# A change to a kernel

A Trainium2 kernel in raw Bass. Each change is traced through the code before it is run; then its result is given, and at the end why.

## The inputs

The reference program's inputs, by name, type and shape:

~~~text
x: float32 [2, 256, 48, 48]
L0_conv_ln_g: float32 [256]
L0_conv_ln_b: float32 [256]
L0_conv_skip_scale: float32 [1]
L0_conv_proj_W: float32 [256, 256]
L0_conv_proj_b: float32 [256]
L0_conv_in_W: float32 [64, 128]
L0_conv_conv_W: float32 [128, 1, 3, 3]
L0_conv_conv_b: float32 [128]
L0_conv_x_proj_W: float32 [4, 36, 128]
L0_conv_dt_W: float32 [4, 128, 4]
L0_conv_dt_b: float32 [4, 128]
L0_conv_A_logs: float32 [512, 16]
L0_conv_Ds: float32 [512]
L0_conv_onorm_g: float32 [128]
L0_conv_onorm_b: float32 [128]
L0_conv_out_W: float32 [128, 64]
L1_ffn_gate_w: float32 [256, 8]
L1_ffn_gate_b: float32 [8]
L1_ffn_W1: float32 [8, 256, 512]
L1_ffn_b1: float32 [8, 512]
L1_ffn_W2: float32 [8, 512, 256]
L1_ffn_b2: float32 [8, 256]
~~~

## The kernel

This version passes the check below. Parts that the changes do not touch are left out, as marked.

~~~python
import math
from contextlib import ExitStack
import concourse.bass as bass
from concourse import mybir
F32 = mybir.dt.float32
BF16 = mybir.dt.bfloat16
F32R = mybir.dt.float32r
U32 = mybir.dt.uint32
I32 = mybir.dt.int32
ALU = mybir.AluOpType
ACT = mybir.ActivationFunctionType
AX = mybir.AxisListType
B, C, H, W = 2, 256, 48, 48
L = H * W
NT = B * L
BR = 4
U = B * BR
DM = C // BR
D = 128
K = 4
R, N = 4, 16
WC = 768
NCH = L // WC
# ... lines 24 to 30 stand in the diff
HARD = tuple(n for n in range(N) if n not in SOFT + WARM)
NB = WC // 128
FLIP, HEAT = 10, 2
TT = 384
NTT = NT // TT
TPI = L // TT
KB = NT // 128
E, HF = 8, 512
HB = HF // 128
TILES = 2 * NT // 128 + E - 1
FAR = 8192
BROWS = 40
ROUND = 12582912.0
class Space:
    def __init__(self, nc, ctx, tag):
        self.nc, self.ctx, self.tag = nc, ctx, tag
    def sb(self, name, shape, dt=F32):
        return self.ctx.enter_context(self.nc.sbuf_tensor(f"{self.tag}_{name}", shape, dt))
    def ps(self, name, shape, dt=F32):
        return self.ctx.enter_context(self.nc.psum_tensor(f"{self.tag}_{name}", shape, dt))
    def sem(self, name):
        return self.nc.alloc_semaphore(f"{self.tag}_{name}")
def products(pe, out, highs, lows, start, stop):
    (wh, xh), (wl, xl) = highs, lows
    pe.matmul(out, wl, xh, start=start, stop=False)
    pe.matmul(out, wh, xl, start=False, stop=False)
    return pe.matmul(out, wh, xh, start=False, stop=stop)
def setup_phase(nc, P, w, keep):
    with ExitStack() as ctx:
        s = Space(nc, ctx, "setup")
        dt_raw = s.sb("dt_raw", [STACK, K, D])
        x_rows = s.sb("x_rows", [R + 2 * N, K, D])
        conv_taps = s.sb("conv_taps", [128, D, 9])
        in_w2 = s.sb("in_w2", [128, D])
        ds4 = s.sb("ds4", [D, K])
        a_log = s.sb("a_log", [D, K, N])
        a_exp = s.sb("a_exp", [D, K, N])
        sel_f32 = s.sb("sel_f32", [128, N, 128])
        ps_w = s.ps("ps_w", [128, 4, 512])
        loaded, ones_set, ident_set = s.sem("loaded"), s.sem("ones_set"), s.sem("ident_set")
        bc_ps, exp_done, a_done = s.sem("bc_ps"), s.sem("exp_done"), s.sem("a_done")
        pool_set, dt_clear, dt_here, dt_cut = s.sem("pool_set"), s.sem("dt_clear"), s.sem("dt_here"), s.sem("dt_cut")
        loads = []
        loads.append((x_rows[:, :, :], w["x_proj_W"].rearrange("k c d -> c k d")))
        late = [(dt_raw[40:41, :, :], w["dt_b"].rearrange("(a k) d -> a k d", a=1))]
        for r in range(2):
            for at in (32, 96):
                for k in (2 * r, 2 * r + 1):
                    late.append((dt_raw[at + R * r:at + R * r + R, k, :], w["dt_W"][k].rearrange("d r -> r d")))
        for half in range(2):
            loads.append((in_w2[64 * half:64 * half + 64, :], w["in_W"]))
        loads.append((conv_taps[:, :, :], w["conv_W"].rearrange("d a y x -> (a d) (y x)").partition_broadcast(128)))
        loads.append((ds4[:, :], w["Ds"].rearrange("(k d) -> d k", k=K)))
        loads.append((keep["conv_b"][:, :], w["conv_b"].rearrange("(d a) -> d a", a=1)))
        loads.append((keep["onorm_g"][:, :], w["onorm_g"].rearrange("(d a) -> d a", a=1)))
        loads.append((keep["onorm_b"][:, :], w["onorm_b"].rearrange("(d a) -> d a", a=1)))
        loads.append((keep["out_W"][:, :], w["out_W"]))
        loads.append((keep["ln_g"][:, :], w["ln_g"].rearrange("(h p) -> p h", h=2)))
        loads.append((keep["ln_b"][:, :], w["ln_b"].rearrange("(h p) -> p h", h=2)))
        loads.append((keep["proj_b"][:, :], w["proj_b"].rearrange("(h p) -> p h", h=2)))
        loads.append((keep["proj_W"][:, :, :], w["proj_W"].rearrange("(h p) n -> p h n", h=2)))
        loads.append((keep["skip"][:, :], w["skip_scale"].partition_broadcast(64)))
        loads.append((a_log[:, :, :], w["A_logs"].rearrange("(k d) n -> d k n", k=K)))
        n_loads = len(loads)
        block = ctx.enter_context(nc.Block())
        @block.sync
        def _(sp):
            for dst, src in loads:
                sp.dma_start(dst, src, allow_slow_non_contiguous=True).then_inc(loaded, 16)
            sp.wait_ge(dt_clear, 1)
            for dst, src in late:
                sp.dma_start(dst, src, allow_slow_non_contiguous=True).then_inc(dt_here, 16)
        @block.gpsimd
        def _(pool):
            pool.memset(dt_raw[:, :, :], 0.0).then_inc(dt_clear, 1)
            pool.memset(keep["w_bc"][:, :, :], 0.0).then_inc(pool_set, 1)
            pool.memset(keep["ident"][:, :], 0.0).then_inc(ones_set, 1)
            pool.memset(keep["ones_c"][:, :], 1.0 / C).then_inc(pool_set, 1)
            pool.memset(keep["ones_d"][:, :], 1.0 / D).then_inc(pool_set, 1)
            pool.memset(keep["ones"][:, :], 1.0).then_inc(pool_set, 1)
            pool.memset(keep["eps"][:, :], 1e-5).then_inc(pool_set, 1)
            pool.memset(keep["ln_2_20"][:, :], 20 * math.log(2.0))
            pool.memset(sel_f32[:, :, :], 0.0).then_inc(ones_set, 1)
            pool.wait_ge(ones_set, 2)
            pool.affine_select(out=keep["ident"][:, :], in_=keep["ident"][:, :], compare_op=ALU.not_equal,
                               fill=1.0, base=0, pattern=[[-1, 128]], channel_multiplier=1).then_inc(ident_set, 1)
            for part in range(2):
                pool.wait_ge(ident_set, part + 1)
                v = sel_f32[:, :, :]
                pool.affine_select(out=v, in_=v, compare_op=ALU.not_equal, fill=1.0, base=-N * part,
                                   pattern=[[-1, N], [0, 128]], channel_multiplier=1).then_inc(ident_set, 1)
            pool.wait_ge(ident_set, 3)
            pool.tensor_copy(keep["b_sel"][:, :, :], sel_f32[:, :, :])
        @block.tensor
        def _(pe):
            pe.wait_ge(loaded, 16 * n_loads)
            pe.wait_ge(ident_set, 1)
            for k in range(K):
                mm = pe.transpose(ps_w[:, k, 0:R + 2 * N], x_rows[:, k, :], keep["ident"][0:R + 2 * N, 0:R + 2 * N])
            mm.then_inc(bc_ps, 1)
        @block.scalar
        def _(act):
            act.wait_ge(loaded, 16 * n_loads)
            act.activation(a_exp[:, :, :], a_log[:, :, :], ACT.Exp).then_inc(exp_done, 1)
            act.wait_ge(dt_here, 16 * len(late))
            act.activation(keep["w_dt"][:, :, :], dt_raw[:, :, :], ACT.Copy).then_inc(dt_cut, 1)
        @block.vector
# ... lines 138 to 150 stand in the diff
                for k in range(2):
                    d = p + 2 * k
# ... lines 153 to 159 stand in the diff
        s = Space(nc, ctx, tag)
        x = s.sb("x", [128, LN, 2, TT])
        xc = s.sb("xc", [128, LN, 2, TT])
        sq = s.sb("sq", [128, LN, 2, TT])
        sd = s.sb("sd", [128, LN, TT])
        rs = s.sb("rs", [128, LN, TT])
        ps_m = s.ps("ps_m", [128, LN, 512])
        ps_v = ps_m
        came = [s.sem(f"came{i}") for i in range(LN)]
        link = [s.sem(f"link{i}") for i in range(LN)]
        gone = [s.sem(f"gone{i}") for i in range(LN)]
        STEP = 8
        block = ctx.enter_context(nc.Block())
        sv = src.rearrange("b (h p) (i t) -> b i p h t", h=2, t=TT)
        dv = dst.rearrange("b (h p) (i t) -> b i p h t", h=2, t=TT)
        @block.sync
        def _(sp):
            for ln in range(LN):
                sp.sem_inc(link[ln], 1)
                sp.sem_inc(gone[ln], 16)
            with sp.Fori(0, B) as b:
                with sp.Fori(0, TPI // LN) as i:
                    for ln in range(LN):
                        sp.wait_ge(link[ln], b * (STEP * TPI // LN) + i * STEP + 1)
                        sp.dma_start(x[:, ln, :, :], sv[b, i * LN + ln]).then_inc(came[ln], 16)
                    for ln in range(LN):
                        sp.wait_ge(link[ln], b * (STEP * TPI // LN) + i * STEP + STEP + 1)
                        sp.dma_start(dv[b, i * LN + ln], sq[:, ln, :, :]).then_inc(gone[ln], 16)
            for ln in range(LN):
                sp.wait_ge(gone[ln], 16 * (NTT // LN) + 16)
        @block.tensor
        def _(pe):
            with pe.Fori(0, NTT // LN) as i:
                for ln in range(LN):
                    pe.wait_ge(came[ln], i * 16 + 16)
                    for h in range(2):
                        mm = pe.matmul(ps_m[:, ln, 0:TT], keep["ones_c"][:, :], x[:, ln, h, :], start=h == 0, stop=h == 1)
                    mm.then_inc(link[ln], 1)
                for ln in range(LN):
                    pe.wait_ge(link[ln], i * STEP + 4)
                    for h in range(2):
                        mm = pe.matmul(ps_v[:, ln, 0:TT], keep["ones_c"][:, :], sq[:, ln, h, :], start=h == 0, stop=h == 1)
                    mm.then_inc(link[ln], 1)
        @block.vector
        def _(dve):
            with dve.Fori(0, NTT // LN) as i:
                for ln in range(LN):
                    dve.wait_ge(link[ln], i * STEP + 2)
                    mean = ps_m[:, ln, 0:TT].unsqueeze(1).to_broadcast([128, 2, TT])
                    dve.tensor_tensor(xc[:, ln, :, :], x[:, ln, :, :], mean, ALU.subtract).then_inc(link[ln], 1)
                for ln in range(LN):
                    dve.wait_ge(link[ln], i * STEP + 7)
                    inv = rs[:, ln, :].unsqueeze(1).to_broadcast([128, 2, TT])
                    dve.tensor_tensor(xc[:, ln, :, :], xc[:, ln, :, :], inv, ALU.mult).then_inc(link[ln], 1)
# ... lines 214 to 236 left out
def delta_phase(nc, P, keep):
    with ExitStack() as ctx:
# ... lines 239 to 243 left out
        cut = [s.sb(f"cut{i}", [STACK, L], F32R) for i in range(2)]
# ... lines 245 to 247 left out
        ps_a = [s.ps(f"ps_a{i}", [128, PIECE]) for i in range(3)]
        ps_e = [s.ps(f"ps_e{i}", [128, PIECE]) for i in range(3)]
        ps_b = s.ps("ps_b", [128, PIECE])
        ps_c = s.ps("ps_c", [128, PIECE])
        cleared, ones_set, xs_ready, xt_ready = s.sem("cleared"), s.sem("ones_set"), s.sem("xs_ready"), s.sem("xt_ready")
# ... lines 253 to 256 left out
        a_full, b_full, c_full, c_taken = (s.sem(x) for x in ("a_full", "b_full", "c_full", "c_taken"))
        even_taken, odd_taken, hi_done, lo_done = (s.sem(x) for x in ("even_taken", "odd_taken", "hi_done", "lo_done"))
# ... lines 259 to 261 left out
        G = U * PAIRS
# ... lines 263 to 267 left out
        bcd = P["bc"].rearrange("u (r p) b n l -> u p b r n l", p=PAIRS)
        cutd = P["cut"].rearrange("u (r p) a n l -> u p a r n l", p=PAIRS)
# ... lines 270 to 276 left out
        def conv_block(g, i):
            u, p = divmod(g, PAIRS)
# ... lines 279 to 283 left out
        def _(sp):
# ... lines 285 to 292 left out
            def store_bc(g):
                u, p = divmod(g, PAIRS)
                sp.wait_ge(even_taken, 3 * g + 3)
                sp.wait_ge(lo_done, TPI * g + TPI)
                for b in range(2):
                    sp.dma_start(bcd[u, p, b], bc[g % 2][64 * b:64 * b + 32, :]).then_inc(bc_out[g % 2], 16)
                for a in range(2):
                    sp.dma_start(cutd[u, p, a], cut[g % 2][64 * a:64 * a + 32, :].bitcast(F32)).then_inc(bc_out[g % 2], 16)
            def store_dd(g):
                u, p = divmod(g, PAIRS)
                for j in range(CG):
                    r, c = divmod(j, NCH)
                    sp.wait_ge(du_done, CG * g + j + 1)
                    for k, x in enumerate((de, du)):
                        sp.dma_start(P["dd"][u, p + 2 * r, c, :, k, :], x[g % 2][:, j * WC:j * WC + WC]).then_inc(dd_out[g % 2], 16)
            sp.wait_ge(cleared, 1)
            load_image(0)
            load_image(1)
            store_xs(0)
            load_image(2)
            store_bc(0)
            for g in range(G):
                u, p = divmod(g, PAIRS)
                if g:
                    store_dd(g - 1)
                if g + 1 < G:
                    store_bc(g + 1)
                if p == 0 and u + 1 < U:
                    store_xs(u + 1)
                    if u + 3 < U:
                        load_image(u + 3)
            store_dd(G - 1)
            for k in range(2):
                sp.wait_ge(dd_out[k], 32 * CG * (G // 2))
                sp.wait_ge(bc_out[k], 64 * (G // 2))
            for k in range(3):
                sp.wait_ge(xs_out[k], 16 * ((U + 2 - k) // 3))
        @block.tensor
        def _(pe):
            def convolve(unit, t, first, last):
                o = ps_c[:, 0:TT]
                ov = o.rearrange("p (r w) -> p r w", w=W)
                iv = img[unit % 2][:, :].rearrange("p (r w) -> p r w", w=W)
                r0 = t * (TT // W)
                RB = TT // W
                if first == 0:
                    if t == 0:
                        pe.wait_ge(img_here[unit % 2], 32 * (unit // 2) + 32)
                    pe.wait_ge(c_taken, unit * TPI + t)
                taps = [(dx, one) for dx in (1, 0, 2) for one in range(2)]
                for n in range(first, last):
# ... lines 344 to 353 stand in the diff
                u, p = divmod(g, PAIRS)
                m = TPI * g + b
                if b == 0:
                    if p == 0:
                        pe.wait_ge(xs_ready, u + 1)
                    else:
                        pe.wait_ge(xt_ready, u + 1)
                if m:
# ... lines 362 to 368 stand in the diff
                pe.wait_ge(lo_done, TPI * g + blocks_for(i))
                if n >= 3:
                    pe.wait_ge(v_done, n - 2)
# ... lines 372 to 378 stand in the diff
            for t in range(3):
                convolve(1, t, 0, 6)
            pe.wait_ge(ones_set, 2)
            for b in range(TPI):
                project(0, b)
            for g in range(G):
                for i in range(IG):
                    expand(g, i)
                    if proj_block(g, i):
                        project(*proj_block(g, i))
                    if conv_block(g, i) and i % 3 < 2:
                        convolve(*conv_block(g, i), 3 * (i % 3), 3 * (i % 3) + 3)
        @block.scalar
        def _(act):
            def silu(u):
                act.wait_ge(c_taken, TPI * u + TPI)
                act.activation(xs[u % 3][:, :], xs[u % 3][:, :], ACT.Silu, bias=keep["conv_b"][:, 0:1]).then_inc(xs_ready, 1)
            def take_block(g, b):
                m = TPI * g + b
                act.wait_ge(b_full, m + 1)
                if b == 0 and g >= 2:
                    act.wait_ge(bc_out[g % 2], 64 * (g // 2))
                    act.wait_ge(a_full, IG * (g - 1))
                if m % 2 == 0:
                    act.activation(bc[g % 2][:, b * TT:b * TT + TT], ps_b[0:6 * N, 0:TT], ACT.Copy).then_inc(even_taken, 1)
                act.activation(cut[g % 2][0:40, b * TT:b * TT + TT], ps_b[0:40, 0:TT], ACT.Copy).then_inc(hi_done, 1)
            def magnitude(n):
                act.wait_ge(a_full, n + 1)
                act.activation(mag[n % 3][:, :], ps_a[n % 3][:, :], ACT.Abs).then_inc(mag_done, 1)
            def log(g, r):
                act.wait_ge(co_done, IG * g + 3 * r + 3)
                x = du[g % 2][:, r * 3 * PIECE:(r + 1) * 3 * PIECE]
                act.activation(x, x, ACT.Ln, bias=1.0).then_inc(ln_done, 1)
            silu(0)
            act.wait_ge(ones_set, 2)
            for b in range(TPI):
                take_block(0, b)
            magnitude(0)
            for g in range(G):
                for i in range(IG):
                    n = g * IG + i
                    if n + 1 < G * IG:
                        magnitude(n + 1)
                    act.wait_ge(mag_done, n + 1)
                    if n >= 3:
                        act.wait_ge(co_done, n - 2)
                    act.activation(ps_e[n % 3][:, :], mag[n % 3][:, :], ACT.Exp, scale=-1.0).then_inc(ex_done, 1)
                    if i + 1 < IG and proj_block(g, i + 1):
                        take_block(*proj_block(g, i + 1))
                for r in range(LOGS):
                    log(g, r)
                if g % PAIRS == 0 and g // PAIRS + 1 < U:
                    silu(g // PAIRS + 1)
        @block.vector
        def _(dve):
            def take_conv(unit, t):
                if t == 0 and unit >= 3:
                    dve.wait_ge(xs_out[unit % 3], 16 * (unit // 3))
                    dve.wait_ge(du_done, CG * (PAIRS * (unit - 3) + 1))
                    dve.wait_ge(xt_ready, unit - 2)
                dve.wait_ge(c_full, unit * TPI + t + 1)
                dve.tensor_copy(xs[unit % 3][:, t * TT:t * TT + TT], ps_c[:, 0:TT]).then_inc(c_taken, 1)
            def take_block(g, b):
                m = TPI * g + b
                dve.wait_ge(hi_done, m + 1)
# ... lines 444 to 450 stand in the diff
                dve.wait_ge(v_done, IG * g + (j * WC + WC - 1) // PIECE + 1)
                dve.tensor_tensor(de[g % 2][:, at], de[g % 2][:, at], du[g % 2][:, at], ALU.add).then_inc(de_done, 1)
# ... lines 453 to 460 stand in the diff
                take_conv(0, t)
            for t in range(3):
                take_conv(1, t)
            for b in range(TPI):
                take_block(0, b)
            for g in range(G):
                for i in range(IG):
                    n = g * IG + i
                    at = slice(i * PIECE, i * PIECE + PIECE)
                    if i == 0 and g >= 2:
                        dve.wait_ge(dd_out[g % 2], 32 * CG * (g // 2))
                    dve.wait_ge(ex_done, n + 1)
                    dve.tensor_scalar(du[g % 2][:, at], ps_e[n % 3][:, :], 1.0, -1.0, ALU.add, ALU.add).then_inc(dm_done, 1)
                    if i + 1 < IG and proj_block(g, i + 1):
                        take_block(*proj_block(g, i + 1))
                    dve.wait_ge(dm_done, n + 1)
                    dve.tensor_tensor(de[g % 2][:, at], ps_e[n % 3][:, :], du[g % 2][:, at], ALU.subtract).then_inc(co_done, 1)
                    if conv_block(g, i) and i % 3 == 1:
                        take_conv(*conv_block(g, i))
                    dve.wait_ge(co_done, n + 1)
                    dve.scalar_tensor_tensor(de[g % 2][:, at], ps_a[n % 3][:, :], 0.0, de[g % 2][:, at], ALU.max, ALU.add).then_inc(v_done, 1)
                    if g and 0 < i <= CG:
                        add_log(g - 1, i - 1)
            for j in range(CG):
                add_log(G - 1, j)
        @block.gpsimd
        def _(pool):
            def turn(u):
                pool.wait_ge(xs_ready, u + 1)
                if u >= 2:
                    pool.wait_ge(b_full, TPI * (PAIRS * (u - 2) + 2))
                pool.tensor_copy(xt[u % 2][:, :].rearrange("p (w h) -> p w h", h=H),
                                 xs[u % 3][:, :].rearrange("p (h w) -> p w h", h=H)).then_inc(xt_ready, 1)
            def drive(g, j):
                u, p = divmod(g, PAIRS)
                at, c = slice(j * WC, j * WC + WC), j % NCH
                x = xs[u % 3] if p == 0 else xt[u % 2]
                pool.wait_ge(de_done, CG * g + j + 1)
                pool.tensor_tensor(du[g % 2][:, at], de[g % 2][:, at], x[:, c * WC:c * WC + WC], ALU.mult).then_inc(du_done, 1)
            turn(0)
            for g in range(G):
                for j in range(CG):
                    drive(g, j)
                if g % PAIRS == 0 and g // PAIRS + 1 < U:
                    turn(g // PAIRS + 1)
def scan_phase(nc, P, keep):
    with ExitStack() as ctx:
# ... lines 508 to 511 left out
        cut = ring("cut", 2, dt=F32R)
        c_rep, b_rep = ring("c_rep", CR), ring("b_rep", SR)
        da, bu = ring("da", DR), ring("bu", SR)
        rows = ring("rows", 2, (N, WC))
# ... lines 516 to 530 left out
        steps = [(p + 2 * r, (NCH - 1 - c if r else c), c == 0, r) for p in range(PAIRS) for r in range(2) for c in range(NCH)]
# ... lines 532 to 543 left out
        def _(sp):
            def load_step(u, st, tile0):
# ... lines 546 to 549 left out
                sp.dma_start(cut[st % 2][0:2 * N, :].bitcast(F32), P["cut"][u, k, :, :, cn * WC:cn * WC + WC].rearrange("a n l -> (a n) l")).then_inc(dd_here[st % 2], 16)
                sp.dma_start(rows[st % 2][:, :], P["bc"][u, k, 0, :, cn * WC:cn * WC + WC]).then_inc(dd_here[st % 2], 16)
# ... lines 552 to 561 left out
            def unit(u, first, last):
                for t in range(TILES):
# ... lines 564 to 566 left out
                    if first and st == 0 and n == 0:
                        for q in range(2):
                            kk, cc, _, _ = steps[q]
                            sp.dma_start(dd[q][:, :, :], P["dd"][u, kk, cc]).then_inc(dd_here[q], 16)
                            sp.dma_start(cut[q][0:2 * N, :].bitcast(F32), P["cut"][u, kk, :, :, cc * WC:cc * WC + WC].rearrange("a n l -> (a n) l")).then_inc(dd_here[q], 16)
                            sp.dma_start(rows[q][:, :], P["bc"][u, kk, 0, :, cc * WC:cc * WC + WC]).then_inc(dd_here[q], 16)
# ... lines 573 to 609 left out
        def _(pe):
# ... lines 611 to 618 left out
            def flip(u, st, at, first, last):
# ... lines 620 to 624 left out
                for b in range(NB):
                    mm = pe.transpose(o[:, WC + b * N:WC + b * N + N], rows[st % 2][:, b * 128:b * 128 + 128], keep["ident"][0:N, 0:N])
                mm.then_inc(flip_full, 1)
            def spread(u, t, first, last):
# ... lines 629 to 632 left out
                for lo, hi in pieces:
                    mm = pe.matmul(ps_p[place(t) % PR][:, lo:hi], keep["b_sel"][:, n, :], cut[st % 2][:, lo:hi], start=True, stop=True)
# ... lines 635 to 746 left out
        def _(dve):
            def multiply(u, t):
# ... lines 749 to 753 left out
                dve.tensor_tensor(x, x, dd[st % 2][:, 1, :], ALU.mult).then_inc(mult_done, 1)
            def scan(u, t, first):
# ... lines 756 to 773 left out
                dve.tensor_tensor_scan(view(h[n]), view(x), view(y), start, ALU.mult, ALU.add).then_inc(scan_done, 1)
# ... lines 775 to 782 left out
            for q in range(2):
                dve.memset(cut[q][:, :].bitcast(F32), 0.0).then_inc(cut_clear, 1)
# ... lines 785 to 790 left out
        def _(pool):
            def drive(u, t, first):
# ... lines 793 to 799 left out
                pool.tensor_tensor(bu[f % SR][:, :], dd[st % 2][:, 1, :], b_rep[f % SR][:, :], ALU.mult).then_inc(bu_done, 1)
            def weigh(u, t):
# ... lines 802 to 804 left out
                pool.tensor_tensor(hc[t % HR][:, :], h[t % N][:, :], c_rep[t % CR][:, :], ALU.mult).then_inc(hc_done, 1)
# ... lines 806 to 823 left out
def merge_phase(nc, P, keep):
    LN = 6
    LAST = 13
    with ExitStack() as ctx:
        s = Space(nc, ctx, "merge")
        y4 = s.sb("y4", [128, 2, K, L])
        xn = s.sb("xn", [DM, 2, L])
# ... lines 831 to 847 left out
        def _(sp):
# ... lines 849 to 851 left out
            with sp.Fori(0, U // 2) as i:
                for k in range(2):
                    for ln in range(LN):
                        sp.wait_ge(link[ln], i * (2 * PU) + k * PU + 1)
                    for d in range(K):
# ... lines 857 to 860 left out
        def _(pool):
            with pool.Fori(0, U // 2) as i:
                for k in range(2):
                    pool.wait_ge(came[k], i * (16 * (K + 2)) + 16 * (K + 2))
# ... lines 865 to 870 left out
        def _(dve):
            with dve.Fori(0, U // 2) as i:
                for k in range(2):
                    dve.wait_ge(came[k], i * (16 * (K + 2)) + 16 * (K + 2))
                    for g in range(TL):
# ... lines 876 to 880 left out
                        for ln in range(LN):
                            at = (g * LN + ln) * TT
                            dve.wait_ge(link[ln], base + 1)
                            dve.scalar_tensor_tensor(yy[ln][:, :], xs[:, k, at:at + TT], keep["d_sum"][:, 0:1],
                                                     a[ln][:, :], ALU.mult, ALU.add).then_inc(link[ln], 1)
# ... lines 886 to 889 left out
                        for ln in range(LN):
                            dve.wait_ge(link[ln], base + 4)
                            dve.wait_ge(gone[ln], i * (32 * TL) + 16 * (k * TL + g) + 16)
                            dve.tensor_tensor(yc[ln][:, :], a[ln][:, :], ps_s[ln][:, 0:TT], ALU.subtract).then_inc(link[ln], 1)
                        for ln in range(LN):
                            dve.wait_ge(link[ln], base + 9)
                            dve.tensor_tensor(yy[ln][:, :], yc[ln][:, :], rs[ln][:, :], ALU.mult).then_inc(link[ln], 1)
                        for ln in range(LN):
                            at = (g * LN + ln) * TT
                            dve.wait_ge(link[ln], base + 12)
                            dve.scalar_tensor_tensor(z[ln][0:DM, :], xn[:, k, at:at + TT], keep["skip"][:, 0:1], ps_z[ln][0:DM, 0:TT],
                                                     ALU.mult, ALU.add).then_inc(link[ln], 1)
        @block.tensor
        def _(pe):
            with pe.Fori(0, U // 2) as i:
                for k in range(2):
                    for g in range(TL):
# ... lines 907 to 913 left out
                        for ln in range(LN):
                            pe.wait_ge(link[ln], base + 11)
                            pe.matmul(ps_z[ln][0:DM, 0:TT], keep["out_W"][:, :], ya[ln][:, :], start=True, stop=True).then_inc(link[ln], 1)
        @block.scalar
        def _(act):
            with act.Fori(0, U // 2) as i:
                for k in range(2):
                    for g in range(TL):
# ... lines 922 to 935 left out
                        for ln in range(LN):
                            act.wait_ge(link[ln], base + 13)
                            act.dma_start(zd[i * 2 + k, :, (g * LN + ln) * TT:(g * LN + ln + 1) * TT], z[ln][0:DM, :]).then_inc(gone[ln], 16)
            for ln in range(LN):
                act.wait_ge(gone[ln], 16 * U * TL + 16)
def project_phase(nc, P, keep, f_hi, f_lo):
    LN = 3
    LAST = 17
    with ExitStack() as ctx:
# ... lines 945 to 955 left out
        at = lambda x, i, ln: x[:, :, bass.ds(i * (LN * TT) + ln * TT, TT)]
        both = lambda x: x.unsqueeze(1).to_broadcast([128, 2, TT])
# ... lines 958 to 1028 left out
        def _(dve):
            with dve.Fori(0, NTT // LN) as i:
                for ln in range(LN):
                    dve.wait_ge(link[ln], i * LAST + 4)
                    dve.tensor_tensor(xc[:, ln, :, :], x1[:, ln, :, :], both(ps_s[:, ln, 0:TT]), ALU.subtract).then_inc(link[ln], 1)
                for ln in range(LN):
                    dve.wait_ge(link[ln], i * LAST + 9)
                    dve.tensor_tensor(xh[:, ln, :, :], xc[:, ln, :, :], both(rs[:, ln, :]), ALU.mult).then_inc(link[ln], 1)
# ... lines 1037 to 1039 left out
                for ln in range(LN):
                    dve.wait_ge(link[ln], i * LAST + 15)
                    dve.tensor_tensor(xc[:, ln, :, :], xh[:, ln, :, :], both(inv[:, ln, :]), ALU.mult).then_inc(link[ln], 1)
                for ln in range(LN):
                    dve.wait_ge(link[ln], i * LAST + 17)
                    dve.tensor_tensor(at(f_lo, i, ln), xc[:, ln, :, :], at(f_hi, i, ln).bitcast(F32), ALU.subtract).then_inc(link[ln], 1)
def attention_phase(nc, keep, f_hi, f_lo, o_t, den):
    with ExitStack() as ctx:
# ... lines 1048 to 1056 left out
        hi_done, lo_done = s.sem("hi_done"), s.sem("lo_done")
# ... lines 1058 to 1060 left out
        def _(pe):
# ... lines 1062 to 1070 left out
            def scores(q, j):
                for h in range(2):
                    keys, tokens = slice(j * 128, j * 128 + 128), bass.ds(q * TT, TT)
# ... lines 1074 to 1077 left out
            with pe.Fori(0, NTT) as q:
                scores(q, 0)
                scores(q, 1)
                for j in range(KB):
# ... lines 1082 to 1085 left out
                    pe.wait_ge(lo_done, q * KB + j + 1)
                    for o in range(2):
                        ch = slice(o * 128, o * 128 + 128)
# ... lines 1089 to 1111 left out
        def _(pool):
            with pool.Fori(0, NTT) as q:
                for j in range(KB):
                    pool.wait_ge(hi_done, q * KB + j + 1)
                    pool.tensor_tensor(e_lo[j % 4][:, :], e[j % 4][:, :], e_hi[j % 4][:, :].bitcast(F32), ALU.subtract).then_inc(lo_done, 1)
def blend_phase(nc, P, keep, f_hi, f_lo, o_t, den):
    LN = 3
    LAST = 19
    with ExitStack() as ctx:
# ... lines 1121 to 1125 left out
        ps_b = s.ps("ps_b", [128, LN, 512])
# ... lines 1127 to 1133 left out
        at = lambda x, i, ln: x[:, :, bass.ds(i * (LN * TT) + ln * TT, TT)]
        both = lambda x: x.unsqueeze(1).to_broadcast([128, 2, TT])
# ... lines 1136 to 1150 left out
        def _(dve):
# ... lines 1152 to 1155 left out
            dve.tensor_scalar(den_w[:, :], den_inv[:, :], 1.0 - 0.8, None, ALU.mult).then_inc(summed, 1)
# ... lines 1157 to 1159 left out
            with dve.Fori(0, NTT // LN) as i:
                for ln in range(LN):
# ... lines 1162 to 1164 left out
                    dve.tensor_tensor(dg[:, ln, :, :], eye, w, ALU.mult).then_inc(link[ln], 1)
                for ln in range(LN):
                    dve.wait_ge(link[ln], i * LAST + 3)
                    dve.tensor_tensor(aa[:, ln, :, :], at(o_t, i, ln), both(ps_b[:, ln, 0:TT]), ALU.mult).then_inc(link[ln], 1)
                for ln in range(LN):
                    dve.wait_ge(link[ln], i * LAST + 4)
                    dve.scalar_tensor_tensor(mm_[:, ln, :, :], at(f_lo, i, ln).bitcast(F32), 0.8, aa[:, ln, :, :], ALU.mult, ALU.add).then_inc(link[ln], 1)
                for ln in range(LN):
                    dve.wait_ge(link[ln], i * LAST + 5)
                    dve.scalar_tensor_tensor(mm_[:, ln, :, :], at(f_hi, i, ln).bitcast(F32), 0.8, mm_[:, ln, :, :], ALU.mult, ALU.add).then_inc(link[ln], 1)
# ... lines 1175 to 1177 left out
                for ln in range(LN):
                    dve.wait_ge(link[ln], i * LAST + 11)
                    dve.tensor_tensor(aa[:, ln, :, :], mm_[:, ln, :, :], both(inv[:, ln, :]), ALU.mult).then_inc(link[ln], 1)
# ... lines 1181 to 1184 left out
                for ln in range(LN):
                    dve.wait_ge(link[ln], i * LAST + 14)
                    dve.tensor_tensor(xc[:, ln, :, :], x1[:, ln, :, :], both(ps_s[:, ln, 0:TT]), ALU.subtract).then_inc(link[ln], 1)
                for ln in range(LN):
                    dve.wait_ge(link[ln], i * LAST + 19)
                    dve.tensor_tensor(at(o_t, i, ln), xc[:, ln, :, :], both(rs[:, ln, :]), ALU.mult).then_inc(link[ln], 1)
        @block.tensor
        def _(pe):
            with pe.Fori(0, NTT // LN) as i:
                for ln in range(LN):
                    pe.wait_ge(link[ln], i * LAST + 2)
                    pe.matmul(ps_b[:, ln, 0:TT], keep["ones"][:, :], dg[:, ln, :, :].rearrange("p a b -> p (a b)"),
# ... lines 1197 to 1233 left out
def gate_phase(nc, P, w, keep, xl, we):
    with ExitStack() as ctx:
        s = Space(nc, ctx, "gate")
        raw = [s.sb(f"raw{i}", [128, 2 * HF]) for i in range(2)]
        rows = s.sb("rows", [BROWS, HF + C])
# ... lines 1239 to 1246 left out
        one = s.sb("one", [128, 2, KB, E])
# ... lines 1248 to 1284 left out
        def _(sp):
# ... lines 1286 to 1288 left out
            sp.dma_start(P["xt"][0:1, :], rows[E:E + 1, 0:C]).then_inc(zero_out, 16)
            for at in (0, 32):
                sp.dma_start(rows[at:at + E, 0:HF], w["b1"]).then_inc(rows_here, 16)
                sp.dma_start(rows[at:at + E, HF:HF + C], w["b2"]).then_inc(rows_here, 16)
# ... lines 1293 to 1306 left out
        def _(pool):
            pool.memset(rows[:, :], 0.0).then_inc(zeroed, 1)
# ... lines 1309 to 1317 left out
            for n in range(2 * E):
                _, _, hi, lo = srcs[n]
                pool.wait_ge(hi_cut, n + 1)
                pool.tensor_tensor(lo, raw[n % 2][:, :], hi.bitcast(F32), ALU.subtract).then_inc(lo_cut, 1)
# ... lines 1322 to 1349 left out
        def _(act):
            def cut(n):
# ... lines 1352 to 1360 left out
            act.activation(we["rows"][:, :], rows[:, :], ACT.Copy).then_inc(rows_cut, 1)
            for n in range(2 * E):
                cut(n)
# ... lines 1364 to 1369 left out
        def _(dve):
            dve.wait_ge(rows_cut, 1)
            dve.tensor_tensor(we["rows"][32:32 + E, :], rows[32:32 + E, :], we["rows"][32:32 + E, :].bitcast(F32), ALU.subtract)
# ... lines 1373 to 1382 left out
            dve.tensor_tensor(dif[:, :, :], lg[:, :, :], wide(top[:, :, 0:1]), ALU.subtract)
            dve.tensor_tensor(dif2[:, :, :], top[:, :, 0:2], top[:, :, 0:1].to_broadcast([128, KB, 2]), ALU.subtract).then_inc(step_done, 1)
# ... lines 1385 to 1396 left out
            dve.tensor_scalar(part[:, :], row[:, :], 32.0, 32.0, ALU.is_ge, ALU.mult).then_inc(step_done, 1)
            for c in range(2):
                at = iota[:, 0:KB]
                dve.tensor_scalar(ident[:, c, :], at, 128.0, float(1 + FAR * c), ALU.mult, ALU.add)
            dve.tensor_scalar(spare[:, :], iota[:, 0:TILES], 128.0, float(2 * FAR), ALU.mult, ALU.add).then_inc(step_done, 1)
            dve.wait_ge(step_done, 7)
            dve.tensor_tensor(part[:, :], row[:, :], part[:, :], ALU.subtract).then_inc(step_done, 1)
# ... lines 1404 to 1411 left out
            dve.tensor_tensor_scan(flat(run), flat(mask), flat(tot), 0.0, ALU.mult, ALU.add).then_inc(rank_done, 1)
            dve.wait_ge(rank_done, 2)
            dve.tensor_scalar(num[:, :], run[:, :, 1, KB - 1], 1.0 / 128, 127.0 / 128 - 127.0 / 256, ALU.mult, ALU.add).then_inc(rank_done, 1)
            dve.tensor_tensor(tot[:, :, :, :], run[:, :, :, :], tot[:, :, :, :], ALU.subtract)
# ... lines 1416 to 1418 left out
            dve.tensor_tensor_scan(cum[:, :], keep["ones"][:, 0:E], num[:, :], 0.0, ALU.mult, ALU.add).then_inc(rank_done, 1)
            dve.wait_ge(rank_done, 5)
            dve.tensor_tensor(base[:, :], cum[:, :], num[:, :], ALU.subtract).then_inc(rank_done, 1)
# ... lines 1422 to 1424 left out
            dve.tensor_scalar(base[:, :], base[:, :], 128.0, None, ALU.mult).then_inc(rank_done, 1)
# ... lines 1426 to 1435 left out
            for c in range(2):
                v = tot[:, :, c, :].rearrange("p e j -> p j e")
                last = dve.tensor_tensor(one[:, c, :, :], one[:, c, :, :], v, ALU.mult)
# ... lines 1439 to 1442 left out
            dve.tensor_scalar(qt[:, :], slot[:, :], 1.0 / 128, -127.0 / 256, ALU.mult, ALU.add).then_inc(rank_done, 1)
# ... lines 1444 to 1446 left out
            dve.scalar_tensor_tensor(rt[:, :], qt[:, :], -128.0, slot[:, :], ALU.mult, ALU.add).then_inc(rank_done, 1)
            dve.wait_ge(rank_done, 14)
            name = ident[:, :, :].rearrange("p c j -> p (c j)")
            for n in range(JC):
# ... lines 1451 to 1453 left out
                dve.tensor_scalar(hot_q[n % 2][:, :], iota[:, 0:TILES], qt[:, n:n + 1], name[:, n:n + 1], ALU.is_equal, ALU.mult).then_inc(hot_done, 1)
# ... lines 1455 to 1463 left out
            dve.tensor_tensor(we["v"][:, :, :], ex2[:, :, :], inv[:, :, :].to_broadcast([128, KB, 2]), ALU.mult)
# ... lines 1465 to 1467 left out
            dve.tensor_scalar(far[:, :], ids[:, :], float(FAR), -float(FAR), ALU.is_ge, ALU.mult).then_inc(out_done, 1)
            dve.wait_ge(out_done, 5)
            dve.tensor_tensor(far[:, :], far[:, :], ids[:, :], ALU.add).then_inc(out_done, 1)
            dve.scalar_tensor_tensor(spare[:, :], ids[:, :], 0.0, spare[:, :], ALU.is_equal, ALU.mult).then_inc(out_done, 1)
# ... lines 1472 to 1476 left out
def expert_phase(nc, P, keep, acc, we, out):
    with ExitStack() as ctx:
# ... lines 1479 to 1497 left out
        ov = out.rearrange("b (h p) y x -> b p h (y x)", h=2)
# ... lines 1499 to 1524 left out
        def _(sp):
# ... lines 1526 to 1536 left out
            for t in range(NTT):
# ... lines 1538 to 1541 left out
                sp.dma_start(ov[b, :, :, n * TT:n * TT + TT], acc[:, :, t * TT:t * TT + TT]).then_inc(out_gone, 16)
            sp.wait_ge(out_gone, 16 * NTT)
        @block.tensor
        def _(pe):
# ... lines 1546 to 1552 left out
            def up(i, e):
# ... lines 1554 to 1557 left out
                pe.matmul(o, sel[i % 3][:, :], we["rows"][:, 0:HF], start=True, stop=False)
# ... lines 1559 to 1573 left out
            def down(i, e):
# ... lines 1575 to 1577 left out
                pe.matmul(o, sel[i % 3][:, :], we["rows"][:, HF:HF + C], start=True, stop=False)
# ... lines 1579 to 1632 left out
        def _(dve):
            def cut_x(i):
                dve.wait_ge(xh_done, i + 1)
                v = lambda x: x[:, :, :].rearrange("p a b -> p (a b)")
                dve.tensor_tensor(v(x_lo[i % 2]), ps_x[i % 2][:, 0:C], v(x_hi[i % 2]).bitcast(F32), ALU.subtract).then_inc(xl_done, 1)
# ... lines 1638 to 1643 left out
            for i in range(TILES):
# ... lines 1645 to 1649 left out
                v = lambda x: x[:, :, :].rearrange("p a b -> p (a b)")
                dve.tensor_tensor(v(h_lo[i % 2]), ps_t[i % 2][:, :], v(h_hi[i % 2]).bitcast(F32), ALU.subtract).then_inc(hl_done, 1)
            move_y(TILES - 1)
            def join(t):
                for a in range(BL):
                    dve.wait_ge(first_done, BL * t + a + 1)
                    v = yb[t % 2][:, 0, a, :]
                    dve.scalar_tensor_tensor(v, yb[t % 2][:, 1, a, :], we["v"][:, t * BL + a, 1:2], v, ALU.mult, ALU.add).then_inc(both_done, 1)
            def add(t):
                dve.wait_ge(acc_here, 16 * NTT)
                dve.wait_ge(back_done, t + 1)
                for h in range(2):
                    v = acc[:, h, t * TT:t * TT + TT]
                    last = dve.tensor_tensor(v, v, (ps_x if h == 0 else ps_h)[t % 2][:, 0:TT], ALU.add)
                last.then_inc(out_done, 1)
            join(0)
            for t in range(NTT):
                if t + 1 < NTT:
                    join(t + 1)
                add(t)
def conv_attn_hybrid_kernel(nc, x, w0, w1, out):
    dram = lambda name, shape, dt=F32: nc.dram_tensor(name, shape, dt).ap()
    P = {
        "xn": dram("xn_dram", (B, C, L)),
        "xs": dram("xs_dram", (U, 128, L)),
        "dd": dram("dd_dram", (U, K, NCH, 128, 2, WC)),
        "bc": dram("bc_dram", (U, K, 2, N, L)),
        "cut": dram("cut_dram", (U, K, 2, N, L)),
        "y": dram("y_dram", (U, K, NCH, 128, WC)),
        "z": dram("z_dram", (B, C, L)),
        "zn": dram("zn_dram", (B, C, L)),
        "x1": dram("x1_dram", (NTT, 128, 2, TT)),
        "x2": dram("x2_dram", (NTT, 128, 2, TT)),
        "xt": dram("xt_dram", (1 + NT, C)),
        "y2": dram("y2_dram", (2 * FAR + 1 + TILES * 128, C)),
    }
    with ExitStack() as ctx:
        s = Space(nc, ctx, "keep")
        shapes = {
            "ident": [128, 128], "ones_c": [128, 128], "ones": [128, 128], "eps": [128, 1], "ln_2_20": [128, 1],
            "ln_g": [128, 2], "ln_b": [128, 2], "proj_b": [128, 2], "proj_W": [128, 2, C],
# ... lines 1691 to 1697 stand in the diff
        keep = {name: s.sb(name, shape) for name, shape in shapes.items()}
        with nc.cleanup_on_exit(), ExitStack() as mamba:
            m = Space(nc, mamba, "layer0")
# ... lines 1701 to 1707 stand in the diff
            scan_phase(nc, P, keep)
            merge_phase(nc, P, keep)
        norm_phase(nc, "norm1", P["z"], P["zn"], keep)
        o_t = s.sb("o_t", [128, 2, NT])
        with ExitStack() as attn:
            f_hi, f_lo = (attn.enter_context(nc.sbuf_tensor(n, [128, 2, NT], F32R)) for n in ("f_hi", "f_lo"))
            den = attn.enter_context(nc.sbuf_tensor("den", [128, KB, NTT], F32))
            project_phase(nc, P, keep, f_hi, f_lo)
            attention_phase(nc, keep, f_hi, f_lo, o_t, den)
            blend_phase(nc, P, keep, f_hi, f_lo, o_t, den)
        we = {n: s.sb(n, [128, E * 2 * HF], F32R) for n in ("w1_hi", "w1_lo")}
        we |= {n: s.sb(n, [128, E * HB * C], F32R) for n in ("w2_hi", "w2_lo")}
        we["rows"], we["sel"] = s.sb("rows", [BROWS, HF + C], F32R), s.sb("sel", [BROWS, TILES])
        we["v"], we["own"] = s.sb("v", [128, KB, 2]), s.sb("own", [1, TILES], I32)
        we["from"], we["to"] = s.sb("from", [128, TILES], I32), s.sb("to", [128, TILES], I32)
        gate_phase(nc, P, w1, keep, o_t, we)
        expert_phase(nc, P, keep, o_t, we, out)
_L0 = ["ln_g", "ln_b", "skip_scale", "proj_W", "proj_b", "in_W", "conv_W", "conv_b", "x_proj_W", "dt_W", "dt_b",
       "A_logs", "Ds", "onorm_g", "onorm_b", "out_W"]
_L1 = ["gate_w", "gate_b", "W1", "b1", "W2", "b2"]
def kernel(**inputs):
    import numpy as _np
    import concourse.bacc as _bacc
    from concourse.bass_utils import run_bass_kernel_spmd as _run
    nc = _bacc.Bacc("TRN2", target_bir_lowering=False, num_devices=1)
    arrays, args = {}, {}
    for name, value in inputs.items():
        a = _np.ascontiguousarray(value)
        arrays[f"in_{name}"] = a
        args[name] = nc.dram_tensor(f"in_{name}", a.shape, mybir.dt.from_np(a.dtype), kind="ExternalInput").ap()
    out = nc.dram_tensor("out_x", (B, C, H, W), F32, kind="ExternalOutput").ap()
    conv_attn_hybrid_kernel(nc, args["x"], {n: args[f"L0_conv_{n}"] for n in _L0}, {n: args[f"L1_ffn_{n}"] for n in _L1}, out)
    r = _run(nc, [arrays], core_ids=[0])
    return r.results[0]["out_x"]
~~~

## The check

Each version is built for the chip and then run in the instruction-level simulator with its race detector on. The run must end, and the outputs must be finite and agree with the reference within bounds. A version can fail by a data race, a semaphore race, a deadlock, NaN or inf, wrong values, a read of memory that it has not written, or a refusal by the build. The simulator fills memory that was never written with NaN and refuses most reads of bytes that still belong to an earlier tile.

## Change 1, to the kernel above

~~~diff
--- before.py
+++ after.py
@@ -24,7 +24,7 @@
 HW_ = WC // 2
 STEPS = K * NCH
 PAIRS = 2
-STACK = 104
+STACK = 128
 PIECE = 512
 SOFT = (4, 12)
 WARM = (1, 3, 6, 8, 10, 13, 15)
@@ -138,13 +138,15 @@
         def _(dve):
             dve.wait_ge(exp_done, 1)
             dve.wait_ge(pool_set, 4)
+            dve.memset(keep["w_one"][64:128, :, :], 0.0)
+            dve.memset(keep["w_dt_lo"][64:128, :, :].bitcast(F32), 0.0)
             dve.wait_ge(pool_set, 5)
             dve.tensor_scalar(keep["a_neg"][:, :, :], a_exp[:, :, :], -1.0, None, ALU.mult).then_inc(a_done, 1)
             for dx in range(3):
                 for half in range(2):
                     p = slice(64 * half, 64 * half + 64)
                     dve.tensor_tensor(keep["w_pair"][p, dx, :], in_w2[p, :], conv_taps[p, :, 3 * half + dx], ALU.mult)
-                dve.tensor_tensor(keep["w_one"][:, dx, :], in_w2[0:64, :], conv_taps[0:64, :, 6 + dx], ALU.mult)
+                dve.tensor_tensor(keep["w_one"][0:64, dx, :], in_w2[0:64, :], conv_taps[0:64, :, 6 + dx], ALU.mult)
             dve.tensor_reduce(keep["d_sum"][:, :], ds4[:, :], AX.X, ALU.add)
             dve.wait_ge(bc_ps, 1)
             for p in range(PAIRS):
@@ -153,7 +155,7 @@
                     for to, at, n in ((N * k, R, N), (2 * N + R * k, 0, R), (4 * N + N * k, R + N, N)):
                         dve.tensor_copy(keep["w_bc"][:, p, to:to + n], ps_w[:, d, at:at + n])
             dve.wait_ge(dt_cut, 1)
-            dve.tensor_tensor(keep["w_dt_lo"][:, :, :], dt_raw[0:64, :, :], keep["w_dt"][0:64, :, :].bitcast(F32), ALU.subtract)
+            dve.tensor_tensor(keep["w_dt_lo"][0:64, :, :], dt_raw[0:64, :, :], keep["w_dt"][0:64, :, :].bitcast(F32), ALU.subtract)
 def norm_phase(nc, tag, src, dst, keep):
     LN = 6
     with ExitStack() as ctx:
@@ -344,10 +346,10 @@
                     dx, one = taps[n]
                     a, b = max(0, 1 - dx), min(W, W + 1 - dx)
                     if one:
-                        lhs, rows, x = keep["w_one"][:, dx, :], slice(r0 + 2, r0 + 2 + RB), iv[0:64]
+                        lhs, rows = keep["w_one"][:, dx, :], slice(r0 + 2, r0 + 2 + RB)
                     else:
-                        lhs, rows, x = keep["w_pair"][:, dx, :], slice(r0, r0 + RB), iv
-                    mm = pe.matmul(ov[:, :, a:b], lhs, x[:, rows, a + dx - 1:b + dx - 1], start=n == 0, stop=n == 5)
+                        lhs, rows = keep["w_pair"][:, dx, :], slice(r0, r0 + RB)
+                    mm = pe.matmul(ov[:, :, a:b], lhs, iv[:, rows, a + dx - 1:b + dx - 1], start=n == 0, stop=n == 5)
                 if last == 6:
                     mm.then_inc(c_full, 1)
             def project(g, b):
@@ -362,7 +364,7 @@
                     pe.wait_ge(lo_done, m)
                     pe.wait_ge(even_taken, (m + 1) // 2)
                 x = xs[u % 3] if p == 0 else xt[u % 2]
-                pe.matmul(ps_b[0:6 * N, 0:TT], keep["w_bc"][:, p, :], x[:, b * TT:b * TT + TT], start=True, stop=True).then_inc(b_full, 1)
+                pe.matmul(ps_b[:, 0:TT], keep["w_bc"][:, p, :], x[:, b * TT:b * TT + TT], start=True, stop=True).then_inc(b_full, 1)
             def expand(g, i):
                 n = g * IG + i
                 pe.wait_ge(hi_done, TPI * g + blocks_for(i))
@@ -372,7 +374,7 @@
                 for r, at, a, b in spans(i):
                     d = g % PAIRS + 2 * r
                     pe.matmul(ps_a[n % 3][:, a:b], keep["w_dt"][:, d, :], cut[g % 2][:, at:at + b - a], start=True, stop=False)
-                    mm = pe.matmul(ps_a[n % 3][:, a:b], keep["w_dt_lo"][:, d, :], cut[g % 2][0:64, at:at + b - a], start=False, stop=True)
+                    mm = pe.matmul(ps_a[n % 3][:, a:b], keep["w_dt_lo"][:, d, :], cut[g % 2][:, at:at + b - a], start=False, stop=True)
                 mm.then_inc(a_full, 1)
             for t in range(TPI):
                 convolve(0, t, 0, 6)
@@ -444,7 +446,7 @@
                 if m % 2:
                     dve.tensor_copy(bc[g % 2][:, b * TT:b * TT + TT], ps_b[0:6 * N, 0:TT]).then_inc(odd_taken, 1)
                 at = slice(b * TT, b * TT + TT)
-                dve.tensor_tensor(cut[g % 2][64:STACK, at], ps_b[0:40, 0:TT], cut[g % 2][0:40, at].bitcast(F32), ALU.subtract).then_inc(lo_done, 1)
+                dve.tensor_tensor(cut[g % 2][64:104, at], ps_b[0:40, 0:TT], cut[g % 2][0:40, at].bitcast(F32), ALU.subtract).then_inc(lo_done, 1)
             def add_log(g, j):
                 at = slice(j * WC, j * WC + WC)
                 dve.wait_ge(ln_done, LOGS * g + j // 2 + 1)
@@ -453,8 +455,9 @@
             for k in range(2):
                 dve.memset(img[k][:, :], 0.0)
             for k in range(2):
-                last = dve.memset(cut[k][32:64, :].bitcast(F32), 1.0)
-                last.then_inc(ones_set, 1)
+                dve.memset(cut[k][64:STACK, :].bitcast(F32), 0.0)
+                dve.memset(cut[k][32:64, :].bitcast(F32), 1.0).then_inc(ones_set, 1)
+            dve.wait_ge(ones_set, 2)
             last = dve.memset(mag[0][:, 0:1], 0.0)
             last.then_inc(cleared, 1)
             for t in range(TPI):
@@ -1691,7 +1694,7 @@
         }
         scan_shapes = {
             "ones_d": [128, 128], "a_neg": [D, K, N],
-            "w_bc": [128, PAIRS, 6 * N], "w_pair": [128, 3, D], "w_one": [DM, 3, D],
+            "w_bc": [128, PAIRS, 128], "w_pair": [128, 3, D], "w_one": [128, 3, D],
             "conv_b": [D, 1], "onorm_g": [D, 1], "onorm_b": [D, 1], "out_W": [D, DM], "d_sum": [D, 1],
             "skip": [DM, 1],
         }
@@ -1701,7 +1704,7 @@
             keep |= {name: m.sb(name, shape) for name, shape in scan_shapes.items()}
             keep["b_sel"] = m.sb("b_sel", [128, N, 128], F32R)
             keep["w_dt"] = m.sb("w_dt", [STACK, K, D], F32R)
-            keep["w_dt_lo"] = m.sb("w_dt_lo", [64, K, D], F32R)
+            keep["w_dt_lo"] = m.sb("w_dt_lo", [STACK, K, D], F32R)
             setup_phase(nc, P, w0, keep)
             norm_phase(nc, "norm0", x.rearrange("b c y x -> b c (y x)"), P["xn"], keep)
             delta_phase(nc, P, keep)
~~~

### Trace

1. The diff, in order.
- `STACK` goes from 104 to 128. This touches `dt_raw`, `keep["w_dt"]`, `keep["w_dt_lo"]` and the two `cut` buffers of the delta phase.
- Setup, vector: two new memsets, `w_one[64:128]` and `w_dt_lo[64:128]`. The product into `w_one` is limited to `[0:64]`.
- Setup, vector: the subtraction into `w_dt_lo` is limited to `[0:64]`.
- `convolve`: the `one` taps read `iv` on all 128 partitions.
- `project`: the output is `ps_b[:, 0:TT]`, with `w_bc` 128 columns wide.
- `expand`: the second product reads all of `cut[g % 2]`.
- Delta, vector: the low cut goes to `cut[64:104]`.
- Delta, vector start: a new memset of `cut[k][64:128]` to 0, the increment of `ones_set` moved onto the memset of 1.0, and a new `wait_ge(ones_set, 2)`.
- Shapes: `w_bc` [128, 2, 128], `w_one` [128, 3, D], `w_dt_lo` [128, K, D].

2. `dt_raw` and `w_dt`. `pool.memset(dt_raw[:, :, :], 0.0).then_inc(dt_clear, 1)` covers all 128 rows, and the late loads wait for `dt_clear`. They fill rows 40, 32..39 and 96..103. The scalar engine waits for `dt_here` at 16 * len(late) and copies [128, K, D] into [128, K, D]; the shapes match. Rows 104..127 of `w_dt` are therefore zero, and written.

3. `w_dt_lo`. Is every byte written before the first read? Rows 64..127 come from the new memset, and rows 0..63 from the subtraction after `dt_cut`. The two writes are disjoint. The subtraction's inputs both start at partition 0. The memset starts at partition 64 and goes through `.bitcast(F32)`, which keeps the 4-byte element and its alignment. The first reader is `expand` in the next phase, after setup's `Block`, on the same path by which `w_pair` and the low half of `w_dt_lo` reach it. All 128 rows are written.

4. `w_one`. Partitions 64..127 are zeroed for all three dx. Partitions 0..63 take `in_w2[0:64] * conv_taps[0:64]`, three shapes of [64, D]. The loop over dx writes 0, 1 and 2 and never touches the upper half, so the zeros survive. Could the memsets collide with an older tenant? `w_one` and `w_dt_lo` are allocated in `mamba` before `setup_phase`, the first phase, and no other setup instruction names them. No conflict.

5. The waits around the new memsets. `pool_set` counts `w_bc`, `ones_c`, `ones_d`, `ones`, `eps`: 1 to 5. The vector engine waits for 4, does the memsets, then waits for 5. The increments do not depend on the vector engine, so nothing can block. The narrow copies into `w_bc` come after 5, hence after its memset, which counts first.

6. `w_bc` at 128 columns. For k = 0 and 1 the copies end at 4N + N*k + N = 80 and 96. Columns 96..127 keep the zeros of `pool.memset(keep["w_bc"][:, :, :], 0.0)`, which covers the new shape. The weight slice `[:, p, :]` is 128 x 128, and the output is 128 partitions x 384 fp32 = 1536 bytes, inside one bank.

7. Does writing partitions 96..127 of `ps_b` meet another engine? `ps_b` is its own [128, 512] fp32 tensor, a whole bank. Its readers are `ps_b[0:6 * N, 0:TT]` and `ps_b[0:40, 0:TT]`. Before block m the tensor engine waits for `lo_done` at m and `even_taken` at (m + 1) // 2. For m = 1 that is 1 and 1: the scalar copy of block 0 and the low cut of block 0 are done. For m = 2 it is 2 and 1: block 1's odd copy precedes `lo_done` 2 on the vector queue, and its high cut precedes it through `hi_done`. At the last block m = 95, `lo_done` 95 and `even_taken` 48 cover the even blocks 0..94. The wider quadrant has no reader, and all readers of the old ones are done. The bank question closes on these two waits.

8. `convolve` on 128 partitions. Are the upper 64 partitions of `img` written at rows r0 + 2 to r0 + 2 + RB? With RB = 8 and t = 5, r0 = 40 and the rows end at 50; the lower half already used exactly these rows of the same tile. `dve.memset(img[k][:, :], 0.0)` covers all partitions and all rows, and `cleared` releases the loads after it. The tensor engine waits for `img_here` at 32 per unit, the count of two DMAs. Data there is finite, so zero weights add exactly zero. The wait in `load_image` that guards reuse of the buffer is left out; the printed facts are that `c_full` is raised only when `last == 6`, after every tap. The tap order and `start=n == 0` are unchanged. `lhs` and moving operand both have 128 partitions.

9. `cut` start values. For k = 0 and 1: `cut[k][64:128]` to 0, then `cut[k][32:64]` to 1.0 with one increment each, so `ones_set` ends at 2, as `pe.wait_ge(ones_set, 2)` and `act.wait_ge(ones_set, 2)` require. Could the zero memset, which has no increment of its own, land after a later write? It sits in front of the counted memset on the same queue, and the Trainium skill's page "PSUM — Partial Sum Buffer" gives the vector queue as strict FIFO. FIFO alone speaks of the order of starting; the skill's vector page adds that the next op does not start until the pipe empties, with a warning that this does not make a read-after-write safe. Here the next conflicting access is far away: the low cut of block 0 follows `hi_done` 1, from a scalar instruction that waited for `ones_set` 2, a `b_full` product and nine convolution copies on the vector queue. Between the memset and it lies also the new vector wait for 2.

10. Is the new vector wait a deadlock? Both increments come from earlier instructions on the vector queue itself, needing nothing else. It is met, then `mag` is cleared and `cleared` raised for the sync engine. No cycle.

11. `expand` with 128 rows. Rows 0..39 are the high cut, 40..63 hold 1.0, 64..103 the low cut, 104..127 zero. First product: `w_dt` is zero beyond row 103. Second product: `w_dt_lo` rows 64..127 are zero, and `cut` there is finite, so the sum equals the former 64-row one. Is the low cut present for the columns read? The tensor engine waits for `hi_done` and `lo_done` at TPI * g + blocks_for(i) before both, and the first product already read those rows. The writer of rows 104..127 precedes `ones_set` 2, for which the tensor engine waits.

12. Reuse of `cut[g % 2]`. For g = 2 the scalar engine waits for `a_full` 9, raised by the second product of each piece, now the last reader of rows 64..127, and for `bc_out` 64. The vector's low cut follows `hi_done`. For g = 15 the wait is 126 = 9 * 14, the end of group 13. `cut[64:104]` has 40 rows against `ps_b[0:40]`, so the old meaning of `64:STACK` is kept. `store_bc` reads rows 0..31 and 64..95, all written.

13. Space. Fewer partitions reserve the same bytes on all 128, so only `w_bc` grows, by 2 * 32 * 4 = 256 bytes per partition. The scan phase's total cannot be formed, its ring counts being left out. PSUM is unchanged at 3 + 3 + 1 + 1 banks in the delta phase.

14. Weighing. Every added row is either zero weight against finite data or zero data, and each is written. The riskiest new access is the tensor engine's read of `cut` rows 64..127 in the second product; `pe.wait_ge(lo_done, TPI * g + blocks_for(i))` closes it, together with `ones_set`. The residual doubt is the hidden reuse wait in `load_image` and 256 bytes of space. The forecast is that the version passes.

Verdict before the run: it passes the check (chance of passing: 92 in 100).

### Result

The version passed the check. It also gave the right result on a Trainium2 chip.

## Why change 1 passed

A near version failed with a data race:

~~~text
RaceCondition: Serialization hazard (Pool instruction with Q7 core 4 writing SBUF partitions 64-79 then Pool instruction with Q7 core 0 writing SBUF partitions 64-79): the earlier instruction is Pool instruction #6 and engine Pool is only synchronized with Pool instructions through #4 when the current instruction issues; two Q7 cores both reading, or both writing, the same 16 SBUF partitions at the same time can corrupt data and hang the Pool engine (seen on trn2 hardware). Make the Pool engine wait for the earlier instruction's completion before it issues the current one.
Earlier instruction:
[cut]
~~~

From that version to this one:

~~~diff
--- before.py
+++ after.py
@@ -105,6 +105,4 @@
             pool.memset(dt_raw[:, :, :], 0.0).then_inc(dt_clear, 1)
             pool.memset(keep["w_bc"][:, :, :], 0.0).then_inc(pool_set, 1)
-            pool.memset(keep["w_one"][64:128, :, :], 0.0).then_inc(pool_set, 1)
-            pool.memset(keep["w_dt_lo"][64:128, :, :].bitcast(F32), 0.0).then_inc(pool_set, 1)
             pool.memset(keep["ident"][:, :], 0.0).then_inc(ones_set, 1)
             pool.memset(keep["ones_c"][:, :], 1.0 / C).then_inc(pool_set, 1)
@@ -141,5 +139,7 @@
             dve.wait_ge(exp_done, 1)
             dve.wait_ge(pool_set, 4)
-            dve.wait_ge(pool_set, 7)
+            dve.memset(keep["w_one"][64:128, :, :], 0.0)
+            dve.memset(keep["w_dt_lo"][64:128, :, :].bitcast(F32), 0.0)
+            dve.wait_ge(pool_set, 5)
             dve.tensor_scalar(keep["a_neg"][:, :, :], a_exp[:, :, :], -1.0, None, ALU.mult).then_inc(a_done, 1)
             for dx in range(3):
~~~

The change needs partitions 64..127 of `w_one` and `w_dt_lo` zeroed before use, and the easiest place to break is the engine that zeroes them. Here `dve.memset(keep["w_one"][64:128, :, :], 0.0)` and its `w_dt_lo` partner run on the vector engine, which has no Q7 cores.

In the near version both memsets were Pool instructions. The settled rule counts the cores from the operand's start partition, so in an operand starting at 64 core 0 writes partitions 64-79; in a full-height memset such as `ident` core 4 writes them. The message reports exactly this pair of cores, with Pool synchronized only through #4 while #6 was outstanding. The part of the message shown does not print the instructions, but the only Pool memsets that the near version adds are the two starting at 64, and the full-height memset of `w_bc` stands directly in front of the one of `w_one` with no wait between them. In this version the printed Pool memsets of setup start at partition 0, so each core keeps its partitions from one to the next.

The values hold too: `w_one` rows 64..127 are zero against an `img` cleared over all partitions, and `cut` rows 104..127 are zeroed before `ones_set` reaches 2, for which the tensor engine waits. The removal of two `pool_set` increments is matched by `dve.wait_ge(pool_set, 5)`.

The trace in hindsight. The forecast was right. Steps 3, 4, 8, 9 and 11 decide the values, and step 5 the counts; but no step asks which engine may zero partitions 64..127, the point on which the near version failed. The nine convolution copies of step 9 are right: the diff prints `for t in range(TPI):` above `take_conv(0, t)`, TPI is 2304 / 384 = 6, and three copies of unit 1 follow. Step 1 is false in saying that the increment of `ones_set` moved onto the memset of 1.0: the old `last` was already that memset. Step 3 is false in placing `expand` in the next phase: `norm_phase` runs between `setup_phase` and `delta_phase`. Neither slip touches the outcome. The arithmetic elsewhere recounts: 16 groups of 6 blocks give 96, and 9 * 14 = 126. The pass settles the doubts of step 14, the reuse wait in `load_image` and the 256 bytes.

To carry over. When a change adds a memset of an upper partition range, check its engine: on Pool, an operand starting at partition 64 puts different Q7 cores on those partitions than a neighbouring full-height instruction does, and where both write them, or both read them, needs a completion wait or an explicit drain between them.
